# A change to a kernel

A Trainium2 kernel in raw Bass. Each change is traced through the code before it is run; then its result is given, and at the end why.

## The inputs

From the reference program:

~~~python
kernel_name = 'mk_flamingo_gated_d1_seqx_r4_59f3fa'
~~~

The reference program's inputs, by name, type and shape:

~~~text
x: float32 [4, 512, 512]
ctx_512: float32 [4, 512, 128]
g_xattn: float32 [1]
g_ffn: float32 [1]
L0_xattn_W_k: float32 [128, 128]
L0_xattn_b_k: float32 [128]
L0_xattn_ln_gamma: float32 [512]
L0_xattn_ln_beta: float32 [512]
L0_ffn_gate_w: float32 [512, 32]
L0_ffn_e_bias: float32 [32]
L0_ffn_Wu: float32 [32, 512, 256]
L0_ffn_Wd: float32 [32, 256, 512]
L0_ffn_Wsu: float32 [512, 1024]
L0_ffn_Wsd: float32 [1024, 512]
~~~

## The kernel

This version passes the check below. Parts that the changes do not touch are left out, as marked.

~~~python
from contextlib import ExitStack
import concourse.bass as bass
from concourse import mybir
P = 128
N_BATCH, SEQ, H = 4, 512, 512
DC = 128
TPB = SEQ // P
NT = N_BATCH * TPB
HB = H // P
E, INNER = 32, 256
IB = INNER // P
SI = 1024
SB = SI // P
TOPK, GROUPS, TOP_GROUPS, SCALE = 4, 4, 2, 2.5
EG = E // GROUPS
UNROLL = 4
N_TILES = -(-((NT * P * TOPK + E * (P - 1)) // P) // UNROLL) * UNROLL
W_SLOTS = 4
FAR = -1.0e30
def block_kernel(nc, x, ctx_in, g_xattn, g_ffn, w_k, b_k, ln_gamma, ln_beta,
                 gate_w, e_bias, w_up, w_down, w_sh_up, w_sh_down, out):
    f32, i32, u32 = mybir.dt.float32, mybir.dt.int32, mybir.dt.uint32
    f16, bf16 = mybir.dt.float16, mybir.dt.bfloat16
    ALU, ACT, AX = mybir.AluOpType, mybir.ActivationFunctionType, mybir.AxisListType
    ds = bass.ds
    with ExitStack() as stack:
        def sb(name, shape, dt=f32):
            return stack.enter_context(nc.sbuf_tensor(name, shape, dt))
        def bank(name):
            return stack.enter_context(nc.psum_tensor(name, [P, 512], f32))
        def sem(name):
            return stack.enter_context(nc.semaphore(name))
        h_dram = nc.dram_tensor("h_rows", (NT * P, H), f32).ap()
        y_dram = nc.dram_tensor("y_rows", (N_TILES * P, H), f32).ap()
        X = sb("X", [P, NT, H])
        X2 = X[:, :, :].rearrange("p t n -> p (t n)")
        HR = sb("HR", [P, TPB, H])
# ... lines 38 to 48 left out
        rel = sb("rel", [P, 2, SEQ])
        act = sb("act", [P, 2, SEQ])
        lgT = sb("lgT", [E, SEQ])
        LG = sb("LG", [P, NT, E])
# ... lines 53 to 61 left out
        mhalf = sb("mhalf", [P, TPB])
# ... lines 63 to 83 left out
        w4 = sb("w4", [P, NT * TOPK])
# ... lines 85 to 87 left out
        tend = sb("tend", [P, E])
# ... lines 89 to 91 left out
        s4i = sb("s4i", [P, NT * TOPK], u32)
        sp_i = sb("sp_i", [P, 2, NT * TOPK], u32)
        sp_f = sb("sp_f", [P, 2, NT * TOPK])
        eid = sb("eid", [P, 4])
        eid_i = sb("eid_i", [P, 2], i32)
        tab = sb("tab", [1, 2 * P], i32)
        done_tab = sb("done_tab", [1, E], i32)
        selA = sb("selA", [P, 2, TOPK, P], f16)
        selB = sb("selB", [P, 2, TOPK, N_TILES], f16)
        idx_g = sb("idx_g", [P, N_TILES], u32)
        idx_now = sb("idx_now", [P, UNROLL], u32)
        wu = sb("wu", [P, W_SLOTS, HB, INNER])
        wd = sb("wd", [P, W_SLOTS, IB, H])
        wu2 = wu[:, :, :, :].rearrange("p s h n -> p (s h n)")
        wd2 = wd[:, :, :, :].rearrange("p s h n -> p (s h n)")
        with ExitStack() as attention:
            def at(name, shape):
                return attention.enter_context(nc.sbuf_tensor(name, shape, f32))
            ctx_b = at("ctx_b", [P, TPB, DC])
            ctxT = at("ctxT", [DC, SEQ])
            kvT = at("kvT", [DC, SEQ])
            kv = at("kv", [P, TPB, DC])
            PS = at("PS", [P, TPB, SEQ])
            pT = at("pT", [P, TPB, SEQ])
            outT = at("outT", [DC, SEQ])
            t1 = at("t1", [P, 2, SEQ])
            t2 = at("t2", [P, 2, SEQ])
            ex = at("ex", [P, 2, SEQ])
            gam = at("gam", [P, SEQ])
            bet = at("bet", [P, SEQ])
        xg = sb("xg", [P, UNROLL, H])
        xgT = sb("xgT", [P, 2, HB, P])
        erel = sb("erel", [P, 2, INNER])
        eact = sb("eact", [P, 2, INNER])
        eactT = sb("eactT", [P, 2, IB, P])
        yb = sb("yb", [P, UNROLL, H])
        with ExitStack() as routing:
            tmp = routing.enter_context(nc.sbuf_tensor("tmp", [P, NT, TOPK, E], f32))
            oneh = routing.enter_context(nc.sbuf_tensor("oneh", [P, NT, TOPK, E], f32))
        yg = sb("yg", [P, 2, TOPK, H])
        yidx = sb("yidx", [P, 2, TOPK], u32)
        T = [bank("T0"), bank("T1")]
        U = [bank("U0"), bank("U1")]
        D = [bank("D0"), bank("D1"), bank("D2"), bank("D3")]
        names = """d_small d_x d_ctx d_w d_h d_out
            pool_c pool_r pool_idx pool_cidx
            dve_v dve_p dve_kv dve_pT dve_z dve_e dve_x1 dve_h dve_act dve_sh dve_hT dve_lg dve_ch
            dve_M dve_slot dve_tab dve_sel dve_cr dve_tabT dve_idx dve_eact dve_eT dve_y dve_out dve_cmb
            act_c act_ctxT act_kvT act_pT act_outT act_sim act_e act_r act_hT act_lgT act_sc act_xT act_er
            pe_wk pe_ctxT pe_kvT pe_kv pe_pT pe_outT pe_sim pe_up pe_down pe_hT pe_lgT pe_lg pe_rank
            pe_sel pe_tab pe_ix pe_xT pe_eu pe_eT pe_ed
            sp_w""".split()
        s = {n: sem(n) for n in names}
        d_wt = [sem(f"d_wt{i}") for i in range(W_SLOTS)]
        d_xg = [sem(f"d_xg{i}") for i in range(UNROLL)]
        d_y = [sem(f"d_y{i}") for i in range(UNROLL)]
        d_yg = [sem(f"d_yg{i}") for i in range(2)]
        def wait(eng, name, n):
            eng.wait_ge(s[name], n)
        def wait_first(eng, name, n):
            eng.wait_ge(s["pool_c"], 1)
            eng.wait_ge(s[name], n)
        gate_v = sb("gate_v", [P, 1])
        gate_p = sb("gate_p", [1, 1])
        def gate_pool(pool, name, n):
            wait(pool, name, n)
            pool.tensor_tensor(gate_p[:, :], mhalf[0:1, 0:1], mhalf[0:1, 0:1], ALU.add)
        blk = stack.enter_context(nc.Block())
        @blk.sync
        def _(sp):
# ... lines 162 to 188 left out
            def load(e, slot):
                sp.dma_start(wu[:, slot, :, :], wu_rows[:, ds(e * HB, HB), :]).then_inc(d_wt[slot], 16)
                sp.dma_start(wd[:, slot, :, :], wd_rows[:, ds(e * IB, IB), :]).then_inc(d_wt[slot], 16)
            for e in range(W_SLOTS):
                load(e, e)
            for e in range(W_SLOTS - 1):
                sp.wait_ge(d_wt[e], 32)
                sp.sem_inc(s["sp_w"], 1)
            wait(sp, "dve_tab", 2)
            with sp.Fori(W_SLOTS, E - W_SLOTS + 1, W_SLOTS) as i:
                for j in range(W_SLOTS):
                    free_at = sp.value_load(done_tab[0:1, ds(i + (j - W_SLOTS), 1)], min_val=1, max_val=N_TILES + 1)
# ... lines 201 to 204 left out
                    sp.sem_inc(s["sp_w"], 1)
            sp.wait_ge(d_wt[W_SLOTS - 1], 32 * (E // W_SLOTS))
            sp.sem_inc(s["sp_w"], 1)
            out_rows = out.rearrange("b (t p) n -> p (b t) n", p=P)
            with sp.Fori(0, NT) as t:
                wait(sp, "dve_out", t + 1)
                sp.dma_start(out_rows[:, ds(t, 1), :], X[:, ds(t, 1), :]).then_inc(s["d_out"], 16)
            wait(sp, "d_out", 16 * NT)
        @blk.gpsimd
        def _(pool):
            c = s["pool_c"]
            pool.memset(ident[:, :], 0.0).then_inc(c, 1)
            pool.memset(lower[:, :], 0.0).then_inc(c, 1)
            pool.memset(ones[:, :], 1.0).then_inc(c, 1)
            pool.memset(zeros[:, :], 0.0).then_inc(c, 1)
            pool.memset(mhalf[:, :], -0.5).then_inc(c, 1)
            pool.memset(lt44[:, :, :], 0.0).then_inc(c, 1)
            pool.memset(onesE[:, :], 1.0).then_inc(c, 1)
            pool.iota(iota_i[:, :], pattern=[[1, P]], base=0, channel_multiplier=0).then_inc(c, 1)
            pool.iota(part_i[:, :], pattern=[[0, 1]], base=0, channel_multiplier=1).then_inc(c, 1)
            pool.iota(tok_i[:, :], pattern=[[P, NT]], base=0, channel_multiplier=1).then_inc(c, 1)
            wait(pool, "pool_c", 10)
            pool.affine_select(out=ident[:, :], in_=ident[:, :], compare_op=ALU.not_equal, fill=1.0,
                               base=0, pattern=[[-1, P]], channel_multiplier=1).then_inc(c, 1)
            pool.affine_select(out=lower[:, :], in_=lower[:, :], compare_op=ALU.is_ge, fill=1.0,
                               base=0, pattern=[[-1, P]], channel_multiplier=1).then_inc(c, 1)
            pool.affine_select(out=lt44[:, :, :], in_=lt44[:, :, :], compare_op=ALU.is_ge, fill=1.0,
                               base=0, pattern=[[-1, GROUPS], [1, GROUPS]], channel_multiplier=0).then_inc(c, 1)
            pool.tensor_copy(iota_f[:, :], iota_i[:, :]).then_inc(c, 1)
            pool.tensor_copy(iota_h[:, :], iota_i[:, :]).then_inc(c, 1)
            pool.tensor_copy(part_f[:, :], part_i[:, :]).then_inc(c, 1)
            pool.tensor_copy(tok_f[:, :], tok_i[:, :]).then_inc(c, 1)
            pool.tensor_scalar(edge[:, :], iota_i[:, 0:NT], float(P), 0.0, ALU.mult, ALU.add).then_inc(c, 1)
            with pool.Fori(0, N_BATCH) as b:
                for j in range(3):
                    wait(pool, "dve_v", 3 * b + j + 1)
                    pool.tensor_tensor(rstd[:, j, :], veps[:, :], mhalf[:, :], ALU.pow).then_inc(s["pool_r"], 1)
            wait(pool, "dve_idx", 1)
            wait(pool, "d_h", 16 * N_BATCH)
            def gather(i, u, first):
                if not first:
                    wait_first(pool, "pe_xT", i + (u - UNROLL + 1))
                pool.tensor_copy(idx_now[:, u:u + 1], idx_g[:, ds(i + u, 1)]).then_inc(s["pool_idx"], 1)
                gate_pool(pool, "pool_idx", i + u + 1)
                pool.indirect_dma_start(out=xg[:, u, :], out_offset=None, in_=h_dram[:, :],
                                        in_offset=bass.IndirectOffsetOnAxis(ap=idx_now[:, u:u + 1], axis=0),
                                        bounds_check=NT * P - 1).then_inc(d_xg[u], 16)
            for u in range(UNROLL):
                gather(0, u, True)
            with pool.Fori(UNROLL, N_TILES - UNROLL + 1, UNROLL) as i:
                for u in range(UNROLL):
                    gather(i, u, False)
            for u in range(UNROLL):
                pool.wait_ge(d_y[u], 16 * (N_TILES // UNROLL))
            def combine(t, u, first):
                if not first:
                    wait_first(pool, "dve_cmb", TOPK * (t + (u - 1)))
                pool.tensor_copy(yidx[:, u, :], s4i[:, ds((t + u) * TOPK, TOPK)]).then_inc(s["pool_cidx"], 1)
                gate_pool(pool, "pool_cidx", t + u + 1)
                for k in range(TOPK):
                    pool.indirect_dma_start(out=yg[:, u, k, :], out_offset=None, in_=y_dram[:, :],
                                            in_offset=bass.IndirectOffsetOnAxis(ap=yidx[:, u, k:k + 1], axis=0),
                                            bounds_check=N_TILES * P - 1).then_inc(d_yg[u], 16)
            for u in range(2):
                combine(0, u, True)
            with pool.Fori(2, NT - 1, 2) as t:
                for u in range(2):
                    combine(t, u, False)
        @blk.scalar
        def _(ac):
            def go(out_, in_, func, name, **kw):
                return ac.activation(out_, in_, func, **kw).then_inc(s[name], 1)
            wait(ac, "d_small", 16 * 8)
            go(g_tanh[:, :], g_raw[:, :], ACT.Tanh, "act_c")
            wait(ac, "pe_wk", 1)
# ... lines 280 to 293 left out
            def relu(b, k):
                wait(ac, "pe_up", SB * b + k + 1)
                if k >= 2:
                    wait(ac, "dve_act", SB * b + k - 1)
                elif not (isinstance(b, int) and b == 0):
                    wait(ac, "dve_act", SB * b)
                go(rel[:, k % 2, :], U[k % 2][:, :], ACT.Relu, "act_r")
            def exps(b, it):
                wait(ac, "dve_z", TPB * b + it + 1)
                if it >= 2:
                    wait(ac, "dve_x1", TPB * b + it - 1)
                elif not (isinstance(b, int) and b == 0):
                    wait(ac, "dve_x1", TPB * b + it - 1)
                go(ex[:, it % 2, :], t2[:, it % 2, :], ACT.Exp, "act_e",
                   bias=nmax[:, it:it + 1], accum_out=esum[:, it:it + 1])
            def ends(b):
                slot = b % 2
                for it in (0, 2):
                    wait(ac, "pe_hT", TPB * b + it + 1)
                    dst = hT2[:, ds(slot * (HB * SEQ), HB * SEQ)].rearrange("p (h n) -> p h n", h=HB)
                    go(dst[:, :, it * P:(it + 1) * P], T[0][:, :].rearrange("p (h n) -> p h n", h=HB),
                       ACT.Copy, "act_hT")
                wait(ac, "pe_lgT", b + 1)
                go(lgT[:, :], U[0][0:E, :], ACT.Copy, "act_lgT")
# ... lines 318 to 321 left out
            with ac.Fori(1, N_BATCH) as b:
# ... lines 323 to 327 left out
                ends(b)
            wait(ac, "dve_lg", N_BATCH)
            go(sc[:, :, :], LG[:, :, :], ACT.Sigmoid, "act_sc")
            for k in range(SB):
                relu(N_BATCH - 1, k)
            def tile_in(i, u):
                wait(ac, "pe_xT", i + u + 1)
                go(xgT[:, u % 2, :, :], T[u % 2][:, :].rearrange("p (h n) -> p h n", h=HB), ACT.Copy, "act_xT")
            def tile_relu(i, u):
                wait(ac, "pe_eu", i + u + 1)
                go(erel[:, u % 2, :], U[u % 2][:, 0:INNER], ACT.Relu, "act_er")
            def store(i, u):
                wait(ac, "dve_y", i + u + 1)
                ac.dma_start(y_dram[ds((i + u) * P, P), :], yb[:, u, :]).then_inc(d_y[u], 16)
            tile_in(0, 0)
            tile_relu(0, 0)
            tile_in(0, 1)
            with ac.Fori(0, N_TILES - 2 * UNROLL + 1, UNROLL) as i:
                for u in range(UNROLL):
                    tile_in(i, u + 2)
                    tile_relu(i, u + 1)
                    store(i, u)
            for u in range(UNROLL):
                if u + 2 < UNROLL:
                    tile_in(N_TILES - UNROLL, u + 2)
                if u + 1 < UNROLL:
                    tile_relu(N_TILES - UNROLL, u + 1)
                store(N_TILES - UNROLL, u)
        @blk.vector
        def _(ve):
            chain = [0]
            def link(ins):
                chain[0] += 1
                ins.then_inc(s["dve_ch"], 1)
                wait(ve, "dve_ch", chain[0])
# ... lines 363 to 365 left out
            STEPS = 40
# ... lines 367 to 372 left out
                def settle(w=wait):
                    w(ve, "dve_e", STEPS * b + n[0])
# ... lines 375 to 437 left out
                ve.tensor_copy(LG2[:, ds(b * (TPB * E), TPB * E)], U[1][:, 0:TPB * E]).then_inc(s["dve_lg"], 1)
                wait(ve, "dve_h", TPB * b + TPB)
                assert n[0] == STEPS, n
            def square(b, k):
                wait(ve, "act_r", SB * b + k + 1)
                if k >= 2:
                    wait(ve, "pe_down", SB * b + k - 1)
                elif not (isinstance(b, int) and b == 0):
                    wait(ve, "pe_down", SB * b)
                ve.scalar_tensor_tensor(act[:, k % 2, :], U[k % 2][:, :], 0.0, rel[:, k % 2, :],
                                        ALU.max, ALU.mult).then_inc(s["dve_act"], 1)
            def add_shared(b):
                wait(ve, "pe_down", SB * b + SB)
                for it in range(TPB):
                    xs = X2[:, ds((TPB * b + it) * H, H)]
                    ve.scalar_tensor_tensor(xs, D[it][:, :], g_tanh[:, 1:2], xs, ALU.mult, ALU.add)\
                      .then_inc(s["dve_sh"], 1)
# ... lines 455 to 464 left out
            link(ve.tensor_reduce(m1, grp(sfc), AX.X, ALU.max))
            link(ve.tensor_tensor(grp(sm), grp(sfc), bc8(m1), ALU.is_equal))
            link(ve.tensor_reduce(cnt, grp(sm), AX.X, ALU.add))
            square(last, 0)
            link(ve.scalar_tensor_tensor(sm[:, :, :], sm[:, :, :], FAR, sfc[:, :, :], ALU.mult, ALU.add))
            link(ve.tensor_reduce(m2, grp(sm), AX.X, ALU.max))
            link(ve.tensor_scalar(q, cnt, 2.0, FAR, ALU.is_lt, ALU.mult))
# ... lines 472 to 476 left out
            own = g3.unsqueeze(3).broadcast_to([P, NT, GROUPS, GROUPS])
            link(ve.tensor_tensor(gcmp[:, 0, :, :, :], other, own, ALU.is_gt))
            link(ve.tensor_tensor(gcmp[:, 1, :, :, :], other, own, ALU.is_equal))
            square(last, 1)
            link(ve.tensor_tensor(gcmp[:, 1, :, :, :], gcmp[:, 1, :, :, :],
                                  lt44[:, :, :].unsqueeze(1).broadcast_to([P, NT, GROUPS, GROUPS]), ALU.mult))
            link(ve.tensor_tensor(gcmp[:, 0, :, :, :], gcmp[:, 0, :, :, :], gcmp[:, 1, :, :, :], ALU.add))
# ... lines 484 to 491 left out
                ve.max_index(idx8[:, t, :], top8[:, t, :], sm[:, t, :]).then_inc(s["dve_ch"], 1)
            chain[0] += NT
            wait(ve, "dve_ch", chain[0])
            square(last, 2)
            link(ve.tensor_copy(idxf[:, :, :], idx8[:, :, 0:TOPK]))
            o3 = oneh[:, :, :, :].rearrange("p t k e -> p (t k) e")
            t3 = tmp[:, :, :, :].rearrange("p t k e -> p (t k) e")
# ... lines 499 to 501 left out
            with nc.allow_low_precision("sums are 0 or 1"):
                ve.tensor_reduce(chosen[:, :, :], oneh[:, :, :, :].rearrange("p t k e -> p t e k"), AX.X, ALU.add)\
                  .then_inc(s["dve_M"], 1)
            square(last, 3)
            byk = lambda t: t.unsqueeze(2).broadcast_to([P, NT, TOPK, E])
            link(ve.tensor_tensor(tmp[:, :, :, :], oneh[:, :, :, :], byk(sc[:, :, :]), ALU.mult))
            link(ve.tensor_reduce(w4[:, :], t3, AX.X, ALU.add))
# ... lines 509 to 511 left out
            link(ve.reciprocal(wsum[:, :], wsum[:, :]))
            link(ve.tensor_tensor(w3, w3, wsum[:, :].unsqueeze(2).broadcast_to([P, NT, TOPK]), ALU.mult))
            link(ve.tensor_scalar(w4[:, :], w4[:, :], SCALE, g_tanh[:, 1:2], ALU.mult, ALU.mult))
            square(last, 4)
            wait(ve, "pe_rank", 1)
            for t in range(NT):
                link(ve.tensor_tensor(pre[:, t + 1, :], pre[:, t, :], T[1][:, t * E:(t + 1) * E], ALU.add))
            square(last, 5)
            c3 = tmp[:, 0:NT // TOPK, :, :].rearrange("p t k e -> p (t k e)").rearrange("p (e j) -> p e j", e=E)
            link(ve.tensor_tensor(c3, pre[:, NT, :].unsqueeze(2).broadcast_to([P, E, NT]),
                                  edge[:, :].unsqueeze(1).broadcast_to([P, E, NT]), ALU.is_gt))
            link(ve.tensor_reduce(n_tl[:, :], c3, AX.X, ALU.add))
            link(ve.tensor_tensor_scan(tend[:, :], onesE[:, :], n_tl[:, :], 0.0, ALU.mult, ALU.add))
            ve.tensor_scalar(done_tab[0:1, :], tend[0:1, :], 1.0, None, ALU.add).then_inc(s["dve_tab"], 1)
            link(ve.tensor_tensor(base[:, :], tend[:, :], n_tl[:, :], ALU.subtract))
            link(ve.tensor_scalar(base[:, :], base[:, :], float(P), None, ALU.mult))
            p16 = pre[:, 0:NT, :]
# ... lines 529 to 534 left out
            link(ve.tensor_scalar(eid_i[:, 1:2], eid_i[:, 0:1], W_SLOTS - 1, None, ALU.bitwise_and))
            link(ve.tensor_copy(eid[:, 1:2], eid_i[:, 1:2]))
            ve.tensor_scalar(eid[:, 0:1], eid[:, 0:1], 1.0, None, ALU.add).then_inc(s["dve_tabT"], 1)
            square(last, 6)
            link(ve.tensor_tensor(tmp[:, :, :, :], oneh[:, :, :, :], byk(p16), ALU.mult))
            link(ve.tensor_reduce(s4[:, :], t3, AX.X, ALU.add))
            link(ve.tensor_copy(s4i[:, :], s4[:, :]))
            link(ve.tensor_scalar(sp_i[:, 0, :], s4i[:, :], P - 1, None, ALU.bitwise_and))
            link(ve.tensor_scalar(sp_i[:, 1, :], s4i[:, :], 7, None, ALU.logical_shift_right))
            link(ve.tensor_copy(sp_f[:, :, :], sp_i[:, :, :]))
            square(last, 7)
            spf2 = sp_f[:, :, :].rearrange("p a n -> p (a n)")
            with ve.Fori(0, NT - 1, 2) as t:
                for u in range(2):
                    wait(ve, "pe_sel", t + u + 1)
                    for k in range(TOPK):
# ... lines 551 to 553 left out
                        ve.tensor_scalar(selB[:, u, k, :], iota_h[:, 0:N_TILES], spf2[:, ds(at + NT * TOPK, 1)],
                                         tok_f[:, ds(t + u, 1)], ALU.is_equal, ALU.mult)\
                          .then_inc(s["dve_sel"], 1)
            wait(ve, "pe_tab", 1)
            ve.tensor_copy(tab[0:1, :], U[1][0:1, 0:2 * P]).then_inc(s["dve_tab"], 1)
            wait(ve, "pe_ix", 1)
            ve.tensor_copy(idx_g[:, :], T[0][:, 0:N_TILES]).then_inc(s["dve_idx"], 1)
            add_shared(last)
            wait(ve, "dve_sh", 1 + NT)
            def tile_square(i, u):
                wait(ve, "act_er", i + u + 1)
                ve.scalar_tensor_tensor(eact[:, u % 2, :], U[u % 2][:, 0:INNER], 0.0, erel[:, u % 2, :],
                                        ALU.max, ALU.mult).then_inc(s["dve_eact"], 1)
            def tile_actT(i, u):
                wait(ve, "pe_eT", i + u + 1)
                ve.tensor_copy(eactT[:, u % 2, :, :],
                               D[u % 2][:, 0:INNER].rearrange("p (k n) -> p k n", k=IB)).then_inc(s["dve_eT"], 1)
            def tile_out(i, u, first):
                wait(ve, "pe_ed", i + u + 2)
                if not first:
                    ve.wait_ge(d_y[u], 4 * i)
                ve.tensor_copy(yb[:, u, :], D[2 + u % 2][:, :]).then_inc(s["dve_y"], 1)
            tile_square(0, 0)
            def tiles(i, first=False, final=False):
                for u in range(UNROLL):
                    tile_actT(i, u)
                    if not (final and u == UNROLL - 1):
                        tile_square(i, u + 1)
                    tile_out(i, u, first)
            tiles(0, first=True)
            with ve.Fori(UNROLL, N_TILES - 2 * UNROLL + 1, UNROLL) as i:
                tiles(i)
            tiles(N_TILES - UNROLL, final=True)
            with ve.Fori(0, NT - 1, 2) as t:
                for u in range(2):
                    ve.wait_ge(d_yg[u], 8 * TOPK * t + 16 * TOPK)
                    xs = X2[:, ds((t + u) * H, H)]
                    for k in range(TOPK):
                        w = w4[:, ds((t + u) * TOPK + k, 1)]
                        if k:
                            wait(ve, "dve_cmb", TOPK * (t + u) + k)
                        ve.scalar_tensor_tensor(xs, yg[:, u, k, :], w, xs, ALU.mult, ALU.add)\
                          .then_inc(s["dve_cmb"], 1)
                    wait(ve, "dve_cmb", TOPK * (t + u) + TOPK)
                    ve.sem_inc(s["dve_out"], 1)
        @blk.tensor
        def _(pe):
            def mm(o, l, r, start=True, stop=True):
                return pe.matmul(o, l, r, start=start, stop=stop)
            wait(pe, "d_small", 16 * 8)
            wait(pe, "pool_c", 18)
            pe.transpose(T[0][:, 0:DC], wk[:, :], ident[:, :]).then_inc(s["pe_wk"], 1)
# ... lines 606 to 664 left out
            def shared(b, ks):
                for k in ks:
                    if k == 0:
                        shared_up(b, 0)
                    if k + 1 < SB:
                        shared_up(b, k + 1)
                    shared_down(b, k)
            def ends(b):
                first = isinstance(b, int) and b == 0
                for it in range(TPB):
                    wait(pe, "dve_h", TPB * b + it + 1)
                    if it < 2:
                        wait(pe, ("act_pT", "dve_pT")[it], 2 * b + 2)
                    else:
                        wait(pe, ("act_hT", "dve_hT")[it - 2], 2 * b + 1)
                    for h in range(HB):
                        i_ = pe.transpose(T[it % 2][:, h * P:(h + 1) * P], HR[:, it, h * P:(h + 1) * P], ident[:, :])
                    i_.then_inc(s["pe_hT"], 1)
                wait(pe, "act_hT", 2 * b + 2)
                wait(pe, "dve_hT", 2 * b + 2)
                if not first:
                    wait(pe, "dve_act", SB * b)
                slot = b % 2
                for h in range(HB):
                    i_ = mm(U[0][0:E, :], gate[:, h, :], hT2[:, ds((slot * HB + h) * SEQ, SEQ)], h == 0, h == HB - 1)
                i_.then_inc(s["pe_lgT"], 1)
                wait_first(pe, "act_lgT", b + 1)
                for it in range(TPB):
                    i_ = pe.transpose(U[1][:, it * E:(it + 1) * E], lgT[:, it * P:(it + 1) * P], ident[0:E, 0:E])
                i_.then_inc(s["pe_lg"], 1)
            attend(0)
            ends(0)
            wait(pe, "d_w", 32)
            with pe.Fori(1, N_BATCH) as b:
                attend(b)
                wait(pe, "act_sim", TPB * b + TPB)
                shared(b - 1, range(SB))
                ends(b)
            last = N_BATCH - 1
            wait(pe, "dve_lg", N_BATCH)
            wait(pe, "dve_sh", 1 + TPB * last)
            shared(last, range(0, 4))
            wait(pe, "dve_M", 1)
            ch = chosen[:, :, :].rearrange("p t e -> p (t e)")
            mm(T[0][:, :], lower[:, :], ch)
            mm(T[1][:, :], ones[:, :], ch).then_inc(s["pe_rank"], 1)
            shared(last, range(4, SB))
            wait(pe, "dve_act", SB * N_BATCH)
            wait(pe, "dve_tabT", 1)
            for j in range(2):
                i_ = pe.transpose(U[1][0:1, j * P:(j + 1) * P], eid[:, j:j + 1], ident[:, :])
            i_.then_inc(s["pe_tab"], 1)
            pe.sem_inc(s["pe_sel"], 2)
            wait(pe, "dve_sel", 2 * TOPK)
            mm(T[0][:, 0:N_TILES], zeros[:, :], zeros[:, 0:N_TILES], True, False)
            with pe.Fori(0, NT - 1, 2) as t:
                for u in range(2):
                    wait(pe, "dve_sel", 2 * TOPK * (t + u + 1))
                    for k in range(TOPK):
                        i_ = mm(T[0][:, 0:N_TILES], selA[:, u, k, :], selB[:, u, k, :], False, False)
                    i_.then_inc(s["pe_sel"], 1)
            mm(T[0][:, 0:N_TILES], zeros[:, :], zeros[:, 0:N_TILES], False, True).then_inc(s["pe_ix"], 1)
            wait(pe, "dve_tab", 2)
            def rows(i, u, first):
                pe.wait_ge(d_xg[u % UNROLL], 4 * (i + (u - u % UNROLL)) + 16)
                if not first:
                    wait(pe, "act_xT", i + (u - 1))
                for h in range(HB):
                    i_ = pe.transpose(T[u % 2][:, h * P:(h + 1) * P], xg[:, u % UNROLL, h * P:(h + 1) * P], ident[:, :])
                i_.then_inc(s["pe_xT"], 1)
            slots = [pe.alloc_register(f"w_slot{j}") for j in range(2)]
            def up(i, u, first):
                ready = pe.value_load(tab[0:1, ds(i + u, 1)], min_val=1, max_val=E)
                slot = pe.value_load(tab[0:1, ds(i + (u + P), 1)], min_val=0, max_val=W_SLOTS - 1)
                wait(pe, "sp_w", ready)
                wait(pe, "act_xT", i + (u + 1))
                if not first:
                    wait(pe, "dve_eact", i + (u - 1))
                for h in range(HB):
                    i_ = mm(U[u % 2][:, 0:INNER], xgT[:, u % 2, h, :],
                            wu2[:, ds((slot * HB + h) * INNER, INNER)], h == 0, h == HB - 1)
                i_.then_inc(s["pe_eu"], 1)
                return slot
# ... lines 748 to 767 left out
            def tiles(i, first=False, final=False):
                for u in range(UNROLL):
                    act_t(i, u, first and u < 2)
                    if not (final and u + 2 >= UNROLL):
                        rows(i, u + 2, False)
                    if not (final and u + 1 >= UNROLL):
                        up(i, u + 1, first and u + 1 < 2)
                    down(i, u, first and u < 2)
            tiles(0, first=True)
            with pe.Fori(UNROLL, N_TILES - 2 * UNROLL + 1, UNROLL) as i:
                tiles(i)
            tiles(N_TILES - UNROLL, final=True)
_INS = ["x", "ctx_512", "g_xattn", "g_ffn", "L0_xattn_W_k", "L0_xattn_b_k", "L0_xattn_ln_gamma",
        "L0_xattn_ln_beta", "L0_ffn_gate_w", "L0_ffn_e_bias", "L0_ffn_Wu", "L0_ffn_Wd", "L0_ffn_Wsu",
        "L0_ffn_Wsd"]
def kernel(**inputs):
# ... lines 784 to 788 left out
    for name in _INS:
        a = np.ascontiguousarray(inputs[name])
        arrays[f"in_{name}"] = a
        args.append(nc.dram_tensor(f"in_{name}", a.shape, mybir.dt.from_np(a.dtype), kind="ExternalInput").ap())
    out = nc.dram_tensor("out", inputs["x"].shape, mybir.dt.float32, kind="ExternalOutput").ap()
# ... lines 794 to 797 left out
~~~

## The check

Each version is built for the chip and then run in the instruction-level simulator with its race detector on. The run must end, and the outputs must be finite and agree with the reference within bounds. A version can fail by a data race, a semaphore race, a deadlock, NaN or inf, wrong values, a read of memory that it has not written, or a refusal by the build. The simulator fills memory that was never written with NaN and refuses most reads of bytes that still belong to an earlier tile.

## Change 1, to the kernel above

~~~diff
--- before.py
+++ after.py
@@ -95,48 +95,51 @@
         eid = sb("eid", [P, 4])
         eid_i = sb("eid_i", [P, 2], i32)
         tab = sb("tab", [1, 2 * P], i32)
+        used_tab = sb("used_tab", [1, 2], i32)
         done_tab = sb("done_tab", [1, E], i32)
         selA = sb("selA", [P, 2, TOPK, P], f16)
         selB = sb("selB", [P, 2, TOPK, N_TILES], f16)
         idx_g = sb("idx_g", [P, N_TILES], u32)
         idx_now = sb("idx_now", [P, UNROLL], u32)
-        wu = sb("wu", [P, W_SLOTS, HB, INNER])
-        wd = sb("wd", [P, W_SLOTS, IB, H])
+        yidx = sb("yidx", [P, UNROLL * TOPK], u32)
+        gate_v = sb("gate_v", [P, 1])
+        gate_p = sb("gate_p", [1, 2 * UNROLL + 2])
+        with ExitStack() as early:
+            def at(name, shape, where=early):
+                return where.enter_context(nc.sbuf_tensor(name, shape, f32))
+            wu = at("wu", [P, W_SLOTS, HB, INNER])
+            wd = at("wd", [P, W_SLOTS, IB, H])
+            with ExitStack() as attention:
+                ctx_b = at("ctx_b", [P, TPB, DC], attention)
+                ctxT = at("ctxT", [DC, SEQ], attention)
+                kvT = at("kvT", [DC, SEQ], attention)
+                kv = at("kv", [P, TPB, DC], attention)
+                PS = at("PS", [P, TPB, SEQ], attention)
+                pT = at("pT", [P, TPB, SEQ], attention)
+                outT = at("outT", [DC, SEQ], attention)
+                t1 = at("t1", [P, 2, SEQ], attention)
+                t2 = at("t2", [P, 2, SEQ], attention)
+                ex = at("ex", [P, 2, SEQ], attention)
+                gam = at("gam", [P, SEQ], attention)
+                bet = at("bet", [P, SEQ], attention)
+            xg = at("xg", [P, UNROLL, H])
+            xgT = at("xgT", [P, 2, HB, P])
+            erel = at("erel", [P, 2, INNER])
+            eact = at("eact", [P, 2, INNER])
+            eactT = at("eactT", [P, 2, IB, P])
+            yb = at("yb", [P, UNROLL, H])
+            tmp = at("tmp", [P, NT, TOPK, E])
+            oneh = at("oneh", [P, NT, TOPK, E])
         wu2 = wu[:, :, :, :].rearrange("p s h n -> p (s h n)")
         wd2 = wd[:, :, :, :].rearrange("p s h n -> p (s h n)")
-        with ExitStack() as attention:
-            def at(name, shape):
-                return attention.enter_context(nc.sbuf_tensor(name, shape, f32))
-            ctx_b = at("ctx_b", [P, TPB, DC])
-            ctxT = at("ctxT", [DC, SEQ])
-            kvT = at("kvT", [DC, SEQ])
-            kv = at("kv", [P, TPB, DC])
-            PS = at("PS", [P, TPB, SEQ])
-            pT = at("pT", [P, TPB, SEQ])
-            outT = at("outT", [DC, SEQ])
-            t1 = at("t1", [P, 2, SEQ])
-            t2 = at("t2", [P, 2, SEQ])
-            ex = at("ex", [P, 2, SEQ])
-            gam = at("gam", [P, SEQ])
-            bet = at("bet", [P, SEQ])
-        xg = sb("xg", [P, UNROLL, H])
-        xgT = sb("xgT", [P, 2, HB, P])
-        erel = sb("erel", [P, 2, INNER])
-        eact = sb("eact", [P, 2, INNER])
-        eactT = sb("eactT", [P, 2, IB, P])
-        yb = sb("yb", [P, UNROLL, H])
-        with ExitStack() as routing:
-            tmp = routing.enter_context(nc.sbuf_tensor("tmp", [P, NT, TOPK, E], f32))
-            oneh = routing.enter_context(nc.sbuf_tensor("oneh", [P, NT, TOPK, E], f32))
-        yg = sb("yg", [P, 2, TOPK, H])
-        yidx = sb("yidx", [P, 2, TOPK], u32)
+        yg = sb("yg", [P, UNROLL, TOPK, H])
         T = [bank("T0"), bank("T1")]
         U = [bank("U0"), bank("U1")]
         D = [bank("D0"), bank("D1"), bank("D2"), bank("D3")]
-        names = """d_small d_x d_ctx d_w d_h d_out
+        names = """d_fill d_small d_x d_ctx d_w d_h d_out
             pool_c pool_r pool_idx pool_cidx
             dve_v dve_p dve_kv dve_pT dve_z dve_e dve_x1 dve_h dve_act dve_sh dve_hT dve_lg dve_ch
-            dve_M dve_slot dve_tab dve_sel dve_cr dve_tabT dve_idx dve_eact dve_eT dve_y dve_out dve_cmb
+            dve_M dve_slot dve_tab dve_sel dve_cr dve_tabT dve_idx dve_eact dve_eT dve_y dve_out dve_cmb dve_done
             act_c act_ctxT act_kvT act_pT act_outT act_sim act_e act_r act_hT act_lgT act_sc act_xT act_er
             pe_wk pe_ctxT pe_kvT pe_kv pe_pT pe_outT pe_sim pe_up pe_down pe_hT pe_lgT pe_lg pe_rank
             pe_sel pe_tab pe_ix pe_xT pe_eu pe_eT pe_ed
@@ -145,17 +148,18 @@
         d_wt = [sem(f"d_wt{i}") for i in range(W_SLOTS)]
         d_xg = [sem(f"d_xg{i}") for i in range(UNROLL)]
         d_y = [sem(f"d_y{i}") for i in range(UNROLL)]
-        d_yg = [sem(f"d_yg{i}") for i in range(2)]
+        d_yg = [sem(f"d_yg{i}") for i in range(UNROLL)]
         def wait(eng, name, n):
             eng.wait_ge(s[name], n)
         def wait_first(eng, name, n):
             eng.wait_ge(s["pool_c"], 1)
             eng.wait_ge(s[name], n)
-        gate_v = sb("gate_v", [P, 1])
-        gate_p = sb("gate_p", [1, 1])
-        def gate_pool(pool, name, n):
-            wait(pool, name, n)
-            pool.tensor_tensor(gate_p[:, :], mhalf[0:1, 0:1], mhalf[0:1, 0:1], ALU.add)
+        def load_used(eng):
+            wait(eng, "dve_tab", 3)
+            return eng.value_load(used_tab[0:1, 0:1], min_val=NT * TOPK, max_val=N_TILES)
+        def gate_pool(pool, sem_, n, at=0):
+            pool.wait_ge(sem_, n)
+            pool.tensor_tensor(gate_p[:, at:at + 1], mhalf[0:1, 0:1], mhalf[0:1, 0:1], ALU.add)
         blk = stack.enter_context(nc.Block())
         @blk.sync
         def _(sp):
@@ -194,7 +198,7 @@
             for e in range(W_SLOTS - 1):
                 sp.wait_ge(d_wt[e], 32)
                 sp.sem_inc(s["sp_w"], 1)
-            wait(sp, "dve_tab", 2)
+            wait(sp, "dve_tab", 3)
             with sp.Fori(W_SLOTS, E - W_SLOTS + 1, W_SLOTS) as i:
                 for j in range(W_SLOTS):
                     free_at = sp.value_load(done_tab[0:1, ds(i + (j - W_SLOTS), 1)], min_val=1, max_val=N_TILES + 1)
@@ -205,9 +209,16 @@
                     sp.sem_inc(s["sp_w"], 1)
             sp.wait_ge(d_wt[W_SLOTS - 1], 32 * (E // W_SLOTS))
             sp.sem_inc(s["sp_w"], 1)
+            used = load_used(sp)
+            y_groups = y_dram.rearrange("(t p) n -> p t n", p=P)
+            with sp.Fori(NT * TOPK, N_TILES - UNROLL + 1, UNROLL) as i:
+                with sp.If(i < used):
+                    sp.sem_inc(s["d_fill"], 16)
+                with sp.Else():
+                    sp.dma_start(y_groups[:, ds(i, UNROLL), :], X[:, 0:UNROLL, :]).then_inc(s["d_fill"], 16)
             out_rows = out.rearrange("b (t p) n -> p (b t) n", p=P)
             with sp.Fori(0, NT) as t:
-                wait(sp, "dve_out", t + 1)
+                wait(sp, "dve_cmb", TOPK * (t + 1))
                 sp.dma_start(out_rows[:, ds(t, 1), :], X[:, ds(t, 1), :]).then_inc(s["d_out"], 16)
             wait(sp, "d_out", 16 * NT)
         @blk.gpsimd
@@ -245,31 +256,35 @@
                 if not first:
                     wait_first(pool, "pe_xT", i + (u - UNROLL + 1))
                 pool.tensor_copy(idx_now[:, u:u + 1], idx_g[:, ds(i + u, 1)]).then_inc(s["pool_idx"], 1)
-                gate_pool(pool, "pool_idx", i + u + 1)
+                gate_pool(pool, s["pool_idx"], i + u + 1)
                 pool.indirect_dma_start(out=xg[:, u, :], out_offset=None, in_=h_dram[:, :],
                                         in_offset=bass.IndirectOffsetOnAxis(ap=idx_now[:, u:u + 1], axis=0),
                                         bounds_check=NT * P - 1).then_inc(d_xg[u], 16)
+            used = load_used(pool)
             for u in range(UNROLL):
                 gather(0, u, True)
             with pool.Fori(UNROLL, N_TILES - UNROLL + 1, UNROLL) as i:
+                with pool.If(i < used):
+                    for u in range(UNROLL):
+                        gather(i, u, False)
+            stored = pool.value_load(used_tab[0:1, 1:2], min_val=16, max_val=16 * N_TILES // UNROLL)
+            wait(pool, "d_fill", 16 * (N_TILES - NT * TOPK) // UNROLL)
+            for u in range(UNROLL):
+                gate_pool(pool, d_y[u], stored, 2 + u)
+            def combine(t, first):
+                pool.tensor_copy(yidx[:, :], s4i[:, ds(t * TOPK, UNROLL * TOPK)]).then_inc(s["pool_cidx"], UNROLL)
+                gate_pool(pool, s["pool_cidx"], t + UNROLL, 1)
                 for u in range(UNROLL):
-                    gather(i, u, False)
-            for u in range(UNROLL):
-                pool.wait_ge(d_y[u], 16 * (N_TILES // UNROLL))
-            def combine(t, u, first):
-                if not first:
-                    wait_first(pool, "dve_cmb", TOPK * (t + (u - 1)))
-                pool.tensor_copy(yidx[:, u, :], s4i[:, ds((t + u) * TOPK, TOPK)]).then_inc(s["pool_cidx"], 1)
-                gate_pool(pool, "pool_cidx", t + u + 1)
-                for k in range(TOPK):
-                    pool.indirect_dma_start(out=yg[:, u, k, :], out_offset=None, in_=y_dram[:, :],
-                                            in_offset=bass.IndirectOffsetOnAxis(ap=yidx[:, u, k:k + 1], axis=0),
-                                            bounds_check=N_TILES * P - 1).then_inc(d_yg[u], 16)
-            for u in range(2):
-                combine(0, u, True)
-            with pool.Fori(2, NT - 1, 2) as t:
-                for u in range(2):
-                    combine(t, u, False)
+                    if not first:
+                        gate_pool(pool, s["dve_cmb"], TOPK * (t + (u + 1 - UNROLL)), 2 + UNROLL + u)
+                    for k in range(TOPK):
+                        at = u * TOPK + k
+                        pool.indirect_dma_start(out=yg[:, u, k, :], out_offset=None, in_=y_dram[:, :],
+                                                in_offset=bass.IndirectOffsetOnAxis(ap=yidx[:, at:at + 1], axis=0),
+                                                bounds_check=N_TILES * P - 1).then_inc(d_yg[u], 16)
+            combine(0, True)
+            with pool.Fori(UNROLL, NT - UNROLL + 1, UNROLL) as t:
+                combine(t, False)
         @blk.scalar
         def _(ac):
             def go(out_, in_, func, name, **kw):
@@ -298,6 +313,11 @@
                 elif not (isinstance(b, int) and b == 0):
                     wait(ac, "dve_act", SB * b)
                 go(rel[:, k % 2, :], U[k % 2][:, :], ACT.Relu, "act_r")
+            def relu_last(k, odd=0):
+                b = N_BATCH - 1
+                wait(ac, "pe_up", k + (SB * b + 1))
+                wait(ac, "dve_act", k + (SB * b - 1))
+                go(rel[:, odd, :], U[odd][:, :], ACT.Relu, "act_r")
             def exps(b, it):
                 wait(ac, "dve_z", TPB * b + it + 1)
                 if it >= 2:
@@ -328,8 +348,6 @@
                 ends(b)
             wait(ac, "dve_lg", N_BATCH)
             go(sc[:, :, :], LG[:, :, :], ACT.Sigmoid, "act_sc")
-            for k in range(SB):
-                relu(N_BATCH - 1, k)
             def tile_in(i, u):
                 wait(ac, "pe_xT", i + u + 1)
                 go(xgT[:, u % 2, :, :], T[u % 2][:, :].rearrange("p (h n) -> p h n", h=HB), ACT.Copy, "act_xT")
@@ -339,20 +357,31 @@
             def store(i, u):
                 wait(ac, "dve_y", i + u + 1)
                 ac.dma_start(y_dram[ds((i + u) * P, P), :], yb[:, u, :]).then_inc(d_y[u], 16)
+            used = load_used(ac)
             tile_in(0, 0)
             tile_relu(0, 0)
             tile_in(0, 1)
+            def tiles(i, final=False):
+                for u in range(UNROLL):
+                    if u + 2 < UNROLL:
+                        tile_in(i, u + 2)
+                    elif not final:
+                        with ac.If(i + UNROLL < used):
+                            tile_in(i, u + 2)
+                    if u + 1 < UNROLL:
+                        tile_relu(i, u + 1)
+                    elif not final:
+                        with ac.If(i + UNROLL < used):
+                            tile_relu(i, u + 1)
+                    store(i, u)
             with ac.Fori(0, N_TILES - 2 * UNROLL + 1, UNROLL) as i:
-                for u in range(UNROLL):
-                    tile_in(i, u + 2)
-                    tile_relu(i, u + 1)
-                    store(i, u)
-            for u in range(UNROLL):
-                if u + 2 < UNROLL:
-                    tile_in(N_TILES - UNROLL, u + 2)
-                if u + 1 < UNROLL:
-                    tile_relu(N_TILES - UNROLL, u + 1)
-                store(N_TILES - UNROLL, u)
+                with ac.If(i < used):
+                    tiles(i)
+            with ac.If(used > N_TILES - UNROLL):
+                tiles(N_TILES - UNROLL, final=True)
+            with ac.Fori(0, SB - 1, 2) as k:
+                relu_last(k)
+                relu_last(k + 1, 1)
         @blk.vector
         def _(ve):
             chain = [0]
@@ -465,7 +494,6 @@
             link(ve.tensor_reduce(m1, grp(sfc), AX.X, ALU.max))
             link(ve.tensor_tensor(grp(sm), grp(sfc), bc8(m1), ALU.is_equal))
             link(ve.tensor_reduce(cnt, grp(sm), AX.X, ALU.add))
-            square(last, 0)
             link(ve.scalar_tensor_tensor(sm[:, :, :], sm[:, :, :], FAR, sfc[:, :, :], ALU.mult, ALU.add))
             link(ve.tensor_reduce(m2, grp(sm), AX.X, ALU.max))
             link(ve.tensor_scalar(q, cnt, 2.0, FAR, ALU.is_lt, ALU.mult))
@@ -477,7 +505,6 @@
             own = g3.unsqueeze(3).broadcast_to([P, NT, GROUPS, GROUPS])
             link(ve.tensor_tensor(gcmp[:, 0, :, :, :], other, own, ALU.is_gt))
             link(ve.tensor_tensor(gcmp[:, 1, :, :, :], other, own, ALU.is_equal))
-            square(last, 1)
             link(ve.tensor_tensor(gcmp[:, 1, :, :, :], gcmp[:, 1, :, :, :],
                                   lt44[:, :, :].unsqueeze(1).broadcast_to([P, NT, GROUPS, GROUPS]), ALU.mult))
             link(ve.tensor_tensor(gcmp[:, 0, :, :, :], gcmp[:, 0, :, :, :], gcmp[:, 1, :, :, :], ALU.add))
@@ -492,7 +519,6 @@
                 ve.max_index(idx8[:, t, :], top8[:, t, :], sm[:, t, :]).then_inc(s["dve_ch"], 1)
             chain[0] += NT
             wait(ve, "dve_ch", chain[0])
-            square(last, 2)
             link(ve.tensor_copy(idxf[:, :, :], idx8[:, :, 0:TOPK]))
             o3 = oneh[:, :, :, :].rearrange("p t k e -> p (t k) e")
             t3 = tmp[:, :, :, :].rearrange("p t k e -> p (t k) e")
@@ -502,7 +528,6 @@
             with nc.allow_low_precision("sums are 0 or 1"):
                 ve.tensor_reduce(chosen[:, :, :], oneh[:, :, :, :].rearrange("p t k e -> p t e k"), AX.X, ALU.add)\
                   .then_inc(s["dve_M"], 1)
-            square(last, 3)
             byk = lambda t: t.unsqueeze(2).broadcast_to([P, NT, TOPK, E])
             link(ve.tensor_tensor(tmp[:, :, :, :], oneh[:, :, :, :], byk(sc[:, :, :]), ALU.mult))
             link(ve.tensor_reduce(w4[:, :], t3, AX.X, ALU.add))
@@ -512,16 +537,19 @@
             link(ve.reciprocal(wsum[:, :], wsum[:, :]))
             link(ve.tensor_tensor(w3, w3, wsum[:, :].unsqueeze(2).broadcast_to([P, NT, TOPK]), ALU.mult))
             link(ve.tensor_scalar(w4[:, :], w4[:, :], SCALE, g_tanh[:, 1:2], ALU.mult, ALU.mult))
-            square(last, 4)
             wait(ve, "pe_rank", 1)
             for t in range(NT):
                 link(ve.tensor_tensor(pre[:, t + 1, :], pre[:, t, :], T[1][:, t * E:(t + 1) * E], ALU.add))
-            square(last, 5)
             c3 = tmp[:, 0:NT // TOPK, :, :].rearrange("p t k e -> p (t k e)").rearrange("p (e j) -> p e j", e=E)
             link(ve.tensor_tensor(c3, pre[:, NT, :].unsqueeze(2).broadcast_to([P, E, NT]),
                                   edge[:, :].unsqueeze(1).broadcast_to([P, E, NT]), ALU.is_gt))
             link(ve.tensor_reduce(n_tl[:, :], c3, AX.X, ALU.add))
             link(ve.tensor_tensor_scan(tend[:, :], onesE[:, :], n_tl[:, :], 0.0, ALU.mult, ALU.add))
+            ve.tensor_copy(used_tab[0:1, 0:1], tend[0:1, E - 1:E]).then_inc(s["dve_tab"], 1)
+            link(ve.tensor_scalar(eid[0:1, 2:3], tend[0:1, E - 1:E], float(UNROLL - 1), None, ALU.add))
+            link(ve.tensor_copy(eid_i[0:1, 0:1], eid[0:1, 2:3]))
+            link(ve.tensor_scalar(used_tab[0:1, 1:2], eid_i[0:1, 0:1], 2, 4, ALU.logical_shift_right,
+                                  ALU.logical_shift_left))
             ve.tensor_scalar(done_tab[0:1, :], tend[0:1, :], 1.0, None, ALU.add).then_inc(s["dve_tab"], 1)
             link(ve.tensor_tensor(base[:, :], tend[:, :], n_tl[:, :], ALU.subtract))
             link(ve.tensor_scalar(base[:, :], base[:, :], float(P), None, ALU.mult))
@@ -535,14 +563,12 @@
             link(ve.tensor_scalar(eid_i[:, 1:2], eid_i[:, 0:1], W_SLOTS - 1, None, ALU.bitwise_and))
             link(ve.tensor_copy(eid[:, 1:2], eid_i[:, 1:2]))
             ve.tensor_scalar(eid[:, 0:1], eid[:, 0:1], 1.0, None, ALU.add).then_inc(s["dve_tabT"], 1)
-            square(last, 6)
             link(ve.tensor_tensor(tmp[:, :, :, :], oneh[:, :, :, :], byk(p16), ALU.mult))
             link(ve.tensor_reduce(s4[:, :], t3, AX.X, ALU.add))
             link(ve.tensor_copy(s4i[:, :], s4[:, :]))
             link(ve.tensor_scalar(sp_i[:, 0, :], s4i[:, :], P - 1, None, ALU.bitwise_and))
             link(ve.tensor_scalar(sp_i[:, 1, :], s4i[:, :], 7, None, ALU.logical_shift_right))
             link(ve.tensor_copy(sp_f[:, :, :], sp_i[:, :, :]))
-            square(last, 7)
             spf2 = sp_f[:, :, :].rearrange("p a n -> p (a n)")
             with ve.Fori(0, NT - 1, 2) as t:
                 for u in range(2):
@@ -558,8 +584,6 @@
             ve.tensor_copy(tab[0:1, :], U[1][0:1, 0:2 * P]).then_inc(s["dve_tab"], 1)
             wait(ve, "pe_ix", 1)
             ve.tensor_copy(idx_g[:, :], T[0][:, 0:N_TILES]).then_inc(s["dve_idx"], 1)
-            add_shared(last)
-            wait(ve, "dve_sh", 1 + NT)
             def tile_square(i, u):
                 wait(ve, "act_er", i + u + 1)
                 ve.scalar_tensor_tensor(eact[:, u % 2, :], U[u % 2][:, 0:INNER], 0.0, erel[:, u % 2, :],
@@ -573,29 +597,53 @@
                 if not first:
                     ve.wait_ge(d_y[u], 4 * i)
                 ve.tensor_copy(yb[:, u, :], D[2 + u % 2][:, :]).then_inc(s["dve_y"], 1)
+            used = load_used(ve)
             tile_square(0, 0)
             def tiles(i, first=False, final=False):
                 for u in range(UNROLL):
                     tile_actT(i, u)
-                    if not (final and u == UNROLL - 1):
+                    if u + 1 < UNROLL:
                         tile_square(i, u + 1)
+                    elif not final:
+                        with ve.If(i + UNROLL < used):
+                            tile_square(i, u + 1)
                     tile_out(i, u, first)
             tiles(0, first=True)
             with ve.Fori(UNROLL, N_TILES - 2 * UNROLL + 1, UNROLL) as i:
-                tiles(i)
-            tiles(N_TILES - UNROLL, final=True)
-            with ve.Fori(0, NT - 1, 2) as t:
-                for u in range(2):
-                    ve.wait_ge(d_yg[u], 8 * TOPK * t + 16 * TOPK)
-                    xs = X2[:, ds((t + u) * H, H)]
-                    for k in range(TOPK):
-                        w = w4[:, ds((t + u) * TOPK + k, 1)]
-                        if k:
-                            wait(ve, "dve_cmb", TOPK * (t + u) + k)
-                        ve.scalar_tensor_tensor(xs, yg[:, u, k, :], w, xs, ALU.mult, ALU.add)\
-                          .then_inc(s["dve_cmb"], 1)
-                    wait(ve, "dve_cmb", TOPK * (t + u) + TOPK)
-                    ve.sem_inc(s["dve_out"], 1)
+                with ve.If(i < used):
+                    tiles(i)
+            with ve.If(used > N_TILES - UNROLL):
+                tiles(N_TILES - UNROLL, final=True)
+            ve.memset(gate_v[:, :], 0.0).then_inc(s["dve_done"], 1)
+            def combine(t, u):
+                ve.wait_ge(d_yg[u], 4 * TOPK * t + 16 * TOPK)
+                xs = X2[:, ds((t + u) * H, H)]
+                for k in range(TOPK):
+                    w = w4[:, ds((t + u) * TOPK + k, 1)]
+                    if k:
+                        wait(ve, "dve_cmb", TOPK * (t + u) + k)
+                    ve.scalar_tensor_tensor(xs, yg[:, u, k, :], w, xs, ALU.mult, ALU.add)\
+                      .then_inc(s["dve_cmb"], 1)
+            def square_last(k, odd):
+                b = N_BATCH - 1
+                wait(ve, "act_r", k + (SB * b + 1))
+                wait(ve, "pe_down", k + (SB * b - 1))
+                ve.scalar_tensor_tensor(act[:, odd, :], U[odd][:, :], 0.0, rel[:, odd, :],
+                                        ALU.max, ALU.mult).then_inc(s["dve_act"], 1)
+            square_last(0, 0)
+            square_last(1, 1)
+            with ve.Fori(0, NT - 2 * UNROLL + 1, UNROLL) as t:
+                for u in range(UNROLL):
+                    combine(t, u)
+                    if u % 2:
+                        continue
+                    square_at = [t // 2 + 2, t // 2 + 3][u // 2]
+                    square_last(square_at, u // 2)
+            wait(ve, "dve_cmb", TOPK * (NT - UNROLL))
+            add_shared(last)
+            wait(ve, "dve_sh", 1 + NT)
+            for u in range(UNROLL):
+                combine(NT - UNROLL, u)
         @blk.tensor
         def _(pe):
             def mm(o, l, r, start=True, stop=True):
@@ -700,16 +748,11 @@
                 wait(pe, "act_sim", TPB * b + TPB)
                 shared(b - 1, range(SB))
                 ends(b)
-            last = N_BATCH - 1
-            wait(pe, "dve_lg", N_BATCH)
-            wait(pe, "dve_sh", 1 + TPB * last)
-            shared(last, range(0, 4))
             wait(pe, "dve_M", 1)
             ch = chosen[:, :, :].rearrange("p t e -> p (t e)")
             mm(T[0][:, :], lower[:, :], ch)
             mm(T[1][:, :], ones[:, :], ch).then_inc(s["pe_rank"], 1)
-            shared(last, range(4, SB))
-            wait(pe, "dve_act", SB * N_BATCH)
+            wait(pe, "dve_lg", N_BATCH)
             wait(pe, "dve_tabT", 1)
             for j in range(2):
                 i_ = pe.transpose(U[1][0:1, j * P:(j + 1) * P], eid[:, j:j + 1], ident[:, :])
@@ -724,7 +767,8 @@
                         i_ = mm(T[0][:, 0:N_TILES], selA[:, u, k, :], selB[:, u, k, :], False, False)
                     i_.then_inc(s["pe_sel"], 1)
             mm(T[0][:, 0:N_TILES], zeros[:, :], zeros[:, 0:N_TILES], False, True).then_inc(s["pe_ix"], 1)
-            wait(pe, "dve_tab", 2)
+            used = load_used(pe)
+            wait(pe, "dve_sh", 1 + TPB * (N_BATCH - 1))
             def rows(i, u, first):
                 pe.wait_ge(d_xg[u % UNROLL], 4 * (i + (u - u % UNROLL)) + 16)
                 if not first:
@@ -768,15 +812,25 @@
             def tiles(i, first=False, final=False):
                 for u in range(UNROLL):
                     act_t(i, u, first and u < 2)
-                    if not (final and u + 2 >= UNROLL):
+                    if u + 2 < UNROLL:
                         rows(i, u + 2, False)
-                    if not (final and u + 1 >= UNROLL):
+                    elif not final:
+                        with pe.If(i + UNROLL < used):
+                            rows(i, u + 2, False)
+                    if u + 1 < UNROLL:
                         up(i, u + 1, first and u + 1 < 2)
+                    elif not final:
+                        with pe.If(i + UNROLL < used):
+                            up(i, u + 1, False)
                     down(i, u, first and u < 2)
             tiles(0, first=True)
             with pe.Fori(UNROLL, N_TILES - 2 * UNROLL + 1, UNROLL) as i:
-                tiles(i)
-            tiles(N_TILES - UNROLL, final=True)
+                with pe.If(i < used):
+                    tiles(i)
+            with pe.If(used > N_TILES - UNROLL):
+                tiles(N_TILES - UNROLL, final=True)
+            wait(pe, "dve_done", 1)
+            shared(N_BATCH - 1, range(SB))
 _INS = ["x", "ctx_512", "g_xattn", "g_ffn", "L0_xattn_W_k", "L0_xattn_b_k", "L0_xattn_ln_gamma",
         "L0_xattn_ln_beta", "L0_ffn_gate_w", "L0_ffn_e_bias", "L0_ffn_Wu", "L0_ffn_Wd", "L0_ffn_Wsu",
         "L0_ffn_Wsd"]
~~~

### Trace

1. The diff, hunk by hunk.
 - Names: `used_tab` [1,2]; `yidx` becomes one [P,16] buffer; `gate_p` has 10 columns. `wu`, `wd`, the attention buffers, `xg`..`yb`, `tmp` and `oneh` go into the scope `early`, and `yg` doubles to [P,4,4,512]. New semaphores are `d_fill`, `dve_done` and two more `d_yg`.
 - SP: waits for `dve_tab` 3, fills unused tiles of `y_dram`, and gates the output on `dve_cmb`.
 - Pool: gathers only for `i < used`, then waits on `stored` and `d_fill`; `combine` handles four token tiles at once.
 - ACT, DVE, PE: tile groups under `If`; the last batch's shared FFN moves to the end.
 - DVE: writes `used_tab`; squares are interleaved with combines.

2. Constants. NT*P*TOPK = 8192, plus 32*127 = 4064, is 12256; divided by 128 this is 95, rounded up to N_TILES = 96. `used` is the sum of per-expert ceilings, so it lies in 64..95, inside the bounds of `value_load`.

3. `used_tab`. The scan into `tend` is linked before the copy. Column 1 is ((used+3)>>2)<<4, so used = 77 gives 320 = 16*20 groups. `dve_tab` counts the used copy 1, `done_tab` 2, `tab` 3. Column 1 is linked before increment 2, so every reader after 3 sees both columns. `eid[0:1, 2:3]` and `eid_i[0:1, 0:1]` are scratch; their writes are linked. Lines 529 to 534 are left out. Closed for the printed lines.

4. Group counts. PE, ACT and DVE each run i = 0, 4, ..., 88 under `i < used` (PE and DVE run group 0 without the test), then 92 under `used > 92`. With used = 77 the last group is 76: 80 < 77 is false, so `rows` at u = 2,3 and `up` at u = 3 are skipped. ACT skips `tile_in` and `tile_relu` at the same places, DVE skips the last `tile_square`, and Pool gathered exactly the groups 0, 4, ..., 76. At 88, the guard 92 < used equals the final guard. `d_y[u]` receives 16 per group, 320 in all, which is `stored`. No engine waits for an absent tile.

5. The fill. `Fori(64, 93, 4)` has 8 trips, each worth 16 by either branch: 128 = 16*32//4, the Pool wait. Only the full total is waited for, so the mixture is harmless there. The fill reads X tiles 0..3; their later writers are combines, which need `d_yg`, hence gathers behind `d_fill` 128. That write-after-read is closed. Groups below `used` are stored whole, so all of `y_dram` is written.

6. `yg` over `wu` and `wd`. `yg` is 4*4*512*4 = 32768 bytes; `wu` 16384 and `wd` 16384 cover the same amount, so space does not grow. Could a weight load still land on `yg`? An expert without tiles may go unawaited by PE, but SP waits for `d_wt[3]` 256 before any fill, with the other slots' waits in the unprinted lines 201 to 204. PE's weight reads precede the stores that Pool awaits. Closed as far as printed.

7. PSUM after the removed waits. The rank matmuls into T[0], T[1] follow `act_hT` and `dve_hT` of the last `ends`. U[1] for `eid` follows `dve_lg` 4 and `dve_act` 24. T[0] for tile 0 follows `d_xg`, hence `dve_idx`; U[1] for tile 1 follows `dve_tab` 3; the D banks follow `dve_sh` 13. The late `shared` follows `dve_done`, incremented after all tile reads on DVE. `shared_up` and `shared_down` are left out.

8. Shared tail. `relu_last(k)` waits for `dve_act` k+23, which is square k-2 done; `square_last(k)` waits for `pe_down` k+23, likewise. Squares 0,1, then t = 0: 2,3; t = 4: 4,5; t = 8: 6,7. Eight, with alternating parity. `add_shared(last)` then touches tiles 12..15 before their combines, with `dve_sh` 17 between. No cycle: the stores and gathers need none of these squares.

9. Output and `yg` reuse. `dve_cmb` 4*(t+1) means that token tile t is complete. DVE waits for `d_yg[u]` 64 at t = 0 and 128 at t = 4, matching four gathers of 16. Pool at t = 4, slot u, waits for `dve_cmb` 4*(u+1), the old contents consumed. `yg` is closed.

10. `yidx` reuse. Formerly `wait_first(pool, "dve_cmb", ...)` stood before the copy into `yidx[:, u, :]`, so a consumed tile proved that its gathers had finished. Now `pool.tensor_copy(yidx[:, :], ...)` is the first instruction of `combine(t, False)`. At t = 0: copy, gate on `pool_cidx` 4, sixteen gathers, nothing after. At t = 4 the copy overwrites all 16 columns; is there a wait between the sixteen gathers and it? None. The `dve_cmb` gates come after the copy. At t = 8 the last wait seen is `dve_cmb` 16, which covers the gathers of t = 0, while those of t = 4 that read `yidx` are unproven; t = 12 likewise.

11. Does Pool's queue order close it? The Trainium skill's GPSIMD page says that consecutive Pool instructions are not a barrier between the Q7 cores: one core may start the next instruction while others still work on the last. Its DMA page says that a pair of Q7 cores generates the descriptors. So a core copying its 16 partitions may replace indices that the generating pair has still to read. If the offset is counted as an operand of the DMA itself, only `d_yg` would prove the read finished, and Pool has not met it. The separate `gate_p` columns keep the gates' own writes apart; they do not order `yidx`. The remaining doubt is whether the checker takes the offset as read at issue, in Pool order.

12. Other operands. `gate_p` reaches column 2+4+3 = 9 of 10. `then_inc(s["pool_cidx"], UNROLL)` raises a compute semaphore by 4, where the Trainium skill's overview gives 1; a refusal is possible but not shown.

13. Weighing. Tile counts, fill, PSUM reuse and the shared tail close. The one opening is the unordered overwrite of `yidx` at t = 4, 8 and 12, met on every run. The forecast is a data race there, with real doubt because the moment at which the offsets are read is not settled by the code.

Verdict before the run: it fails with a data race (chance of passing: 45 in 100).

### Result

The version failed with a data race.

~~~text
RaceCondition: Single-core race (core 0)
WRITE(yidx) without proper synchronization with prior op READ(yidx) that updates d_yg0 to 16, but this WRITE only waited on d_yg0 >= 0.
Prior Instruction I-500 :  PL DMACopy out=[dt.float32@yg_set:[[8192, 128], [1, 512]]] in=[dt.float32@y_rows_set:[[512, 12288], [1, 512]], dt.uint32@yidx_set:[[16, 128], [1, 1]], R[Pool_val_12287_498]] queue=qPoolDynamic mode=Copy oob_is_err=True cce_op=AluOpType.bypass single_packet=False ant_dge_precooked=False  update:S[d_yg0]+=16
Current Instruction I-551 :  PL TensorCopy out=[dt.uint32@yidx_set:[[16, 128], [1, 16]]] in=[dt.uint32@s4i_set:R[Pool_tmp_556][[64, 128], [1, 16]]]  update:S[pool_cidx]+=4
~~~

## Trying a fix

Step 10 found this: the WRITE is I-551, the `yidx` copy that raises `pool_cidx` by 4; the READ is I-500, a gather that raises `d_yg0` to 16. A repair that keeps this one copy must wait for all sixteen gathers, 64 per `d_yg` semaphore per group, before the copy. Waiting there on `d_yg` keeps the per-slot `dve_cmb` gates useful.

~~~diff
--- before.py
+++ after.py
@@ -273,4 +273,8 @@
                 gate_pool(pool, d_y[u], stored, 2 + u)
             def combine(t, first):
+                if not first:
+                    pool.wait_ge(s["pool_c"], 1)
+                    for u in range(UNROLL):
+                        pool.wait_ge(d_yg[u], 4 * TOPK * t)
                 pool.tensor_copy(yidx[:, :], s4i[:, ds(t * TOPK, UNROLL * TOPK)]).then_inc(s["pool_cidx"], UNROLL)
                 gate_pool(pool, s["pool_cidx"], t + UNROLL, 1)
~~~

At t = 4, 8 and 12 the waits ask 64, 128 and 192 on each `d_yg[u]`, exactly the increments of the gathers already issued, so every read of `yidx` is over and no deadlock arises. No space is added. The `pool_c` wait follows the form of `wait_first`. The risk is a later fault that the first hid, in the slot reuse of `yg`, the combines with their squares, or the late `shared`, whose helpers are left out. Chance of passing: 68 in 100.

The patched version passed the check.

The pass confirms that waiting on all four `d_yg[u]` before the copy closes the race and that no later fault was hidden; the patched version was not run on a chip. The patch cures the fault: the copy rewrites all 16 columns, so every slot's gathers must be finished before it. It gives up the overlap of that copy with the earlier gathers. The `pool_c` wait adds no order, since Pool already waited for `pool_c` 10, and was not tested alone.

## Why change 1 failed

The deciding rule is the one the message shows: an indirect gather reads its offset tensor until its own semaphore rises, so issuing it on Pool first does not end the read. Before the change, `wait_first(pool, "dve_cmb", ...)` stood before each copy that reused a slot, and DVE raises `dve_cmb` for a slot only after its wait on `d_yg[u]`.

A chip is likely exposed (not run): the GPSIMD page says a Q7 core may start the next Pool instruction while others still work, and the DMA page that a core pair builds the descriptors.

The trace in hindsight. The forecast was right. Step 10 decided it, and its recount holds. Step 8's reason is too wide: the gathers of `combine(t, False)` wait for `dve_cmb`, which DVE raises only after squares 0 and 1. The later ones of these gathers come after further squares. Its conclusion of no cycle stands for the printed lines: the gather of token tile n waits for the combine of tile n - 4 at the latest, that is n - 3 complete tiles, and DVE has issued those combines and the squares between them before it waits for tile n. The squares wait for `act_r` and `pe_down`, which need only squares that come earlier in DVE's order and the tile work that ended before `dve_done`.

Step 11's doubt is settled: the checker counts the offset as an operand of the gather, read until the gather's semaphore rises. Step 12's doubt about `then_inc(..., UNROLL)` is settled for the check: the build accepted it, and the patched version keeps it and passed. Steps 3, 6 and 7 rest partly on left-out lines.

To carry over. When per-slot index copies for indirect gathers are merged into one copy, check that the wait proving the earlier gathers finished still stands before the copy that overwrites their offsets, not only before the next gather.
